# A change to a kernel

A Trainium2 kernel in raw Bass. Each change is traced through the code before it is run; then its result is given, and at the end why.

## The inputs

From the reference program:

~~~python
kernel_name = 'mk_adj_seq_d2_adj_128_4e14c1'
~~~

The reference program's inputs, by name, type and shape:

~~~text
x: float32 [8, 2048, 128]
adj: float32 [8, 2048, 2048]
L0_gnn_W1: float32 [128, 128]
L0_gnn_b1: float32 [128]
L0_gnn_W2: float32 [128, 128]
L0_gnn_b2: float32 [128]
L0_gnn_W3: float32 [128, 128]
L0_gnn_b3: float32 [128]
L1_gnn_W_w: float32 [128, 128]
L1_gnn_W_b: float32 [128]
L1_gnn_A: float32 [128, 128]
L1_gnn_gate_w: float32 [256, 1]
L1_gnn_gate_b: float32 [1]
~~~

## The kernel

This version passes the check below.

~~~python
from contextlib import ExitStack
import concourse.bass as bass
from concourse import mybir
ALU = mybir.AluOpType
ACT = mybir.ActivationFunctionType
F32 = mybir.dt.float32
F32R = mybir.dt.float32r
BF16 = mybir.dt.bfloat16
AX_X = mybir.AxisListType.X
P = 128
N = 2048
Q = 4
C = 32
T = N // P
G = 4
TG = T // G
CH = N // G
L = 3
EPS = 1e-6
NEG = -9000000000000000.0
LOWEST = -3.4e38
END_AT = (17, 19, 21, 23, 25, 27)
ROWS_AT = (12, 13, 15, 16, 19, 21)
W1G = P + 1
GROUPS = [(t, min(t + 3, T)) for t in range(0, T, 3)]
NG = len(GROUPS)
OUT_PARTS = ((0, 3), (3, NG))
NU = L * T * 2
HALF = N // 2
ROWS = 256
NB = ROWS // C
NV = (N // ROWS) * G
PER_J = N // ROWS
NSTG = 3
RINGC = 3
DEG_PARTS = 4
PART = N // DEG_PARTS
DEG_UNITS = DEG_PARTS * T
SHARED = (0, 1, T - 2, T - 1)
def unit_order():
    order = []
    for layer in range(L):
        order += [(layer, t, h) for t in range(T - 2) for h in range(2)]
        order += [(layer, t, h) for h in range(2) for t in (T - 2, T - 1)]
    return order
UNITS = unit_order()
UL = NU // L
ON_POOL = [u % 2 == 1 if u < UL else u % UL < 4 or u % 12 in (1, 3, 6, 8, 11) for u in range(NU)]
HI_ON_DVE = [ON_POOL[u] and u >= UL and u % UL >= 4 for u in range(NU)]
POOL_PER_GRAPH = sum(ON_POOL)
DVE_PER_GRAPH = NU - POOL_PER_GRAPH
HI_DVE_PER_GRAPH = sum(HI_ON_DVE)
HI_ACT_PER_GRAPH = NU - HI_DVE_PER_GRAPH
BIAS_AT = (2 * UL + 8, 2 * UL + 14, 2 * UL + 20, 2 * UL + 24)
SUM_AT = [u for u in range(UL, NU) if 2 <= u % UL < UL - 4]
SUMMED_BY = {u: DEG_UNITS * (i + 1) // len(SUM_AT) for i, u in enumerate(SUM_AT)}
TURNS = {t: (2 * (t - TG), 2 * (t - TG) + 1) for t in range(TG, T - 2)}
TURNS[T - 1] = tuple(range(2 * (T - 2 - TG), 25))
TURNS_LATE = TURNS[T - 1][2:]
X_AFTER = 23
TURN_AT = (1, 3, 5, 7, 9, 11, 13)
RING3 = 19
BUFFER = [(1, 2, 0)[u % 3] if u < RING3 else (1, 2, 0, 3)[u % 4] for u in range(NU)]
def before(u):
    return max((v for v in range(u) if BUFFER[v] == BUFFER[u]), default=None)
def count(u, chosen):
    return sum(1 for v in range(u + 1) if chosen[v])
def last_unit(layer, t):
    return max(u for u, (l, s, _) in enumerate(UNITS) if l == layer and s == t)
def chunk_done(layer, g):
    return max(u for u, (l, _, h) in enumerate(UNITS) if l == layer and h == g // 2)
def stage_count(v, slot):
    return sum(1 for w in range(v + 1) if w % NSTG == slot)
STAGES = [stage_count(NV - 1, s) for s in range(NSTG)]
def gnn_kernel(nc, x, adj, W1, b1, W2, b2, W3, b3, W_w, W_b, A, gate_w, gate_b, out):
    B = x.shape[0]
    nc.disable_value_cache = True
    with ExitStack() as ctx:
        def sem(name):
            return ctx.enter_context(nc.semaphore(name))
        base = (nc.sbuf_base + 63) // 64 * 64
        top = [base]
        def place(nbytes):
            at = top[0]
            top[0] += (nbytes + 31) // 32 * 32
            assert top[0] <= nc.sbuf_usable_end
            return at
        def sb(name, shape, dt, offset):
            return nc.alloc_sbuf_tensor_at(name, shape, dt, offset=offset)
        adj_t = sb("adj_t", [P, T, N], F32, place(T * N * 4))
        blk = [place(N * 4) for _ in range(4)]
        ring0 = place(RINGC * N * 4)
        feat = sb("feat", [P, T, P], F32, blk[0])
        deg_rows = sb("deg_rows", [P, DEG_PARTS, PART], F32, blk[1])
        xs_hi = sb("xs_hi", [P, T, P], F32R, blk[2])
        xs_lo = sb("xs_lo", [P, T, P], F32R, blk[3])
        ut_lo = sb("ut_lo", [P, T, P], F32R, blk[0])
        ht_hi = sb("ht_hi", [P, N], F32R, blk[1])
        ht_lo = sb("ht_lo", [P, N], F32R, blk[2])
        ut_hi = sb("ut_hi", [P, T, P], F32R, blk[3])
        gathered = sb("gathered", [P, T, P], F32, blk[1])
        prob = [sb(f"prob{s}", [P, N], F32, ring0 + s * N * 4) for s in range(RINGC)]
        x4_t = sb("x4_t", [P, T, P], F32, ring0 + 1 * N * 4)
        h_rows = sb("h_rows", [P, T, P], F32, ring0 + 2 * N * 4)
        stage0 = place(NSTG * NB * P * 4)
        stage = [sb(f"stage{s}", [P, NB, P], F32, stage0 + s * NB * P * 4) for s in range(NSTG)]
        pieces = [ring0 + s * N * 4 for s in range(RINGC)] + [stage0]
        a_hi = [sb(f"a_hi{s}", [P, Q, 2 * P], F32R, at) for s, at in enumerate(pieces)]
        a_lo = [sb(f"a_lo{s}", [P, Q, 2 * P], F32R, at + HALF * 4) for s, at in enumerate(pieces)]
        pair0, pair1 = place(CH * 4), place(CH * 4)
        z_sb = [sb("z_sb0", [P, CH], F32, pair0), sb("z_sb1", [P, CH], F32, pair1)]
        x4_back = [sb("x4_back0", [P, CH], F32, pair0), sb("x4_back1", [P, CH], F32, pair1)]
        mask = [sb("mask0", [P, HALF], BF16, pair0), sb("mask1", [P, HALF], BF16, pair1)]
        h_in = [sb(f"h_in{s}", [P, P], F32, place(P * 4)) for s in range(2)]
        ones = sb("ones", [P, P], F32, top[0] - 2 * P * 4)
        diag = sb("diag", [P, Q, C], F32, top[0] - P * 4)
        h_norm = [sb(f"h_norm{s}", [P, P], F32, place(P * 4)) for s in range(2)]
        w_sb = sb("w_sb", [P, L, P], F32, place(L * P * 4))
        ww_g = sb("ww_g", [P, W1G], F32, place(W1G * 4))
        sw_t = sb("sw_t", [P, P], F32, place(P * 4))
        ident_g = sb("ident_g", [P, W1G], F32, place(W1G * 4))
        ident, ww_t = ident_g[:, 0:P], ww_g[:, 0:P]
        bias = sb("bias", [P, L + 1, P], F32, place((L + 1) * P * 4))
        columns = sb("columns", [P, 14 + 10 * T], F32, place((14 + 10 * T) * 4))
        taken = [0]
        def cols(n):
            taken[0] += n
            return columns[:, taken[0] - n:taken[0]]
        wb_col = cols(2)
        gb = cols(1)
        deg_part = cols(DEG_PARTS * T).rearrange("p (t h) -> p t h", h=DEG_PARTS)
        deg, root, newton, dinv = cols(T), cols(T), cols(T), cols(T)
        top_half, top_full, neg_top, total, inv_total = ([cols(1), cols(1)] for _ in range(5))
        coef_x, coef = cols(T), cols(T)
        warm = cols(1)
        raw_ww = sb("raw_ww", [P, P], F32, ring0)
        raw_a = sb("raw_a", [P, P], F32, ring0 + P * 4)
        a_sym = sb("a_sym", [P, P], F32, ring0 + 2 * P * 4)
        ps_all = ctx.enter_context(nc.psum_tensor("ps_z", [P, N], F32))
        ps_z = [ps_all[:, g * CH:(g + 1) * CH] for g in range(G)]
        ps_e = ctx.enter_context(nc.psum_tensor("ps_e", [P, N], F32))
        def bank(g):
            return ps_e[:, g * CH:(g + 1) * CH]
        x4_dram = nc.dram_tensor("x4_dram", (P, N), F32, kind="Internal").ap()
        h_dram = nc.dram_tensor("h_dram", (P, N), F32, kind="Internal").ap()
        s_const = sem("s_const")
        s_ident0, s_ident = sem("s_ident0"), sem("s_ident")
        s_wt, s_sym, s_wc, s_sw, s_swc = sem("s_wt"), sem("s_sym"), sem("s_wc"), sem("s_sw"), sem("s_swc")
        s_x = [sem(f"s_x{i}") for i in range(2)]
        s_rows = [sem(f"s_rows{s}") for s in range(DEG_PARTS)]
        s_deg = sem("s_deg")
        s_degadd = sem("s_degadd")
        s_dsum, s_root, s_newton, s_dinv = sem("s_dsum"), sem("s_root"), sem("s_newton"), sem("s_dinv")
        s_stage = [sem(f"s_stage{s}") for s in range(NSTG)]
        s_turned = sem("s_turned")
        s_hi_act, s_hi_dve = sem("s_hi_act"), sem("s_hi_dve")
        s_lo_dve, s_lo_pool = sem("s_lo_dve"), sem("s_lo_pool")
        s_unit = sem("s_unit")
        s_zsb, s_zw, s_affine, s_h = sem("s_zsb"), sem("s_zw"), sem("s_affine"), sem("s_h")
        s_hb = sem("s_hb")
        s_xhi, s_xlo = sem("s_xhi"), sem("s_xlo")
        s_spill = [sem(f"s_spill{g}") for g in range(G)]
        s_xt, s_xtc = sem("s_xt"), sem("s_xtc")
        s_ht, s_hthi, s_htlo = sem("s_ht"), sem("s_hthi"), sem("s_htlo")
        s_ut, s_uthi, s_utlo = sem("s_ut"), sem("s_uthi"), sem("s_utlo")
        s_hr, s_hrc, s_hrb = sem("s_hr"), sem("s_hrc"), sem("s_hrb")
        s_hspill = [sem(f"s_hspill{i}") for i in range(NG)]
        s_e = sem("s_e")
        s_mask, s_top, s_neg = sem("s_mask"), sem("s_top"), sem("s_neg")
        s_exp, s_prob, s_prob_dve = sem("s_exp"), sem("s_prob"), sem("s_prob_dve")
        s_inv, s_hnorm = sem("s_inv"), sem("s_hnorm")
        s_hin = [sem(f"s_hin{s}") for s in range(2)]
        s_pv = sem("s_pv")
        s_rel_act, s_rel_dve = sem("s_rel_act"), sem("s_rel_dve")
        s_coef, s_gt, s_minus = sem("s_coef"), sem("s_gt"), sem("s_minus")
        s_back = [sem(f"s_back{s}") for s in range(2)]
        s_diff = sem("s_diff")
        s_out = sem("s_out")
        s_ones, s_degp, s_newton0 = sem("s_ones"), sem("s_degp"), sem("s_newton0")
        s_met_dve, s_met_sp = sem("s_met_dve"), sem("s_met_sp")
        def natural(ap, g):
            return ap.rearrange("p (q g x) -> p g q x", q=Q, g=G)[:, g]
        def chunk_of_unit(buf, g):
            return buf[:, :, (g % 2) * P:(g % 2 + 1) * P]
        def half_columns(t, h):
            return adj_t[:, t].rearrange("p (q h x) -> p h q x", q=Q, h=2)[:, h]
        def by_tile(ap):
            return ap.rearrange("p (q s c) -> p q s c", q=Q, s=TG)
        def tile_major(ap):
            return ap.rearrange("p (s q c) -> p q s c", q=Q, s=TG)
        def by_quadrant(ap):
            return ap.rearrange("p (q x) -> p q x", q=Q)
        def tiles(buf, g):
            return buf[:, g * TG:(g + 1) * TG].rearrange("p s f -> p (s f)")
        def node_rows(dram, quadrant, t0, t1):
            per = N // Q
            return dram[quadrant * per + t0 * C:quadrant * per + t1 * C].rearrange("(t c) f -> c t f", c=C)
        def group(bank_ap, n):
            wide = bank_ap[:, 0:n * W1G].rearrange("p (s f) -> p s f", f=W1G)
            return wide[:, :, 0:P], bank_ap[:, P:n * W1G:W1G]
        bias_in = [b1, b2, b3, W_b]
        N_CONST = 5 + len(bias_in) + 4
        def settle(eng, passed):
            eng.sem_inc(passed, 1)
        OUT_INC = 16 * Q * len(OUT_PARTS)
        def load_x(sp, b, half):
            t0, t1 = half * T // 2, (half + 1) * T // 2
            for q in range(Q):
                sp.dma_start(feat[q * C:(q + 1) * C, t0:t1], node_rows(x[b], q, t0, t1)).then_inc(s_x[half], 16)
        def load_rows(sp, b):
            for d in range(DEG_UNITS):
                t, h = d // DEG_PARTS, d % DEG_PARTS
                if t > 0:
                    sp.wait_ge(s_deg, DEG_UNITS * b + d - DEG_PARTS + 1)
                sp.dma_start(deg_rows[:, h], adj[b + 1, t * P:(t + 1) * P, h * PART:(h + 1) * PART]
                             ).then_inc(s_rows[h], 16)
        def load_stage(sp, b, k, v, first=False):
            if v >= NSTG or not first:
                sp.wait_ge(s_turned, NV * k + max(v - NSTG + 1, 0))
            J, r = v // (N // ROWS), v % (N // ROWS)
            for q in range(Q):
                col = q * (N // Q) + J * P
                src = adj[b, r * ROWS:(r + 1) * ROWS, col:col + P].rearrange("(n c) j -> c n j", c=C)
                sp.dma_start(stage[v % NSTG][q * C:(q + 1) * C], src).then_inc(s_stage[v % NSTG], 16)
        def sync_end(sp, b):
            sp.wait_ge(s_top, 2 * T * b + 2 * T)
            for i, (t0, t1) in enumerate(GROUPS):
                if i >= 2:
                    sp.wait_ge(s_diff, NG * b + i - 1)
                sp.dma_start(x4_back[i % 2][:, 0:(t1 - t0) * P], x4_dram[:, t0 * P:t1 * P]).then_inc(s_back[i % 2], 16)
            for i0, i1 in OUT_PARTS:
                sp.wait_ge(s_diff, NG * b + i1)
                t0, t1 = GROUPS[i0][0], GROUPS[i1 - 1][1]
                for q in range(Q):
                    sp.dma_start(node_rows(out[b], q, t0, t1), gathered[q * C:(q + 1) * C, t0:t1]).then_inc(s_out, 16)
            sp.wait_ge(s_out, OUT_INC * b + OUT_INC)
        def sync_layers(sp, b, end, more):
            if end:
                sync_end(sp, b - 1)
            if more:
                load_rows(sp, b)
            for g in range(G):
                sp.wait_ge(s_h, 12 * b + 2 * G + g + 1)
                sp.dma_start(x4_dram[:, g * CH:(g + 1) * CH], tiles(feat, g)).then_inc(s_spill[g], 16)
            for i, (t0, t1) in enumerate(GROUPS):
                sp.wait_ge(s_hrb, NG * b + i + 1)
                sp.dma_start(h_dram[:, t0 * P:t1 * P],
                             h_rows[:, t0:t1].rearrange("p t f -> p (t f)")).then_inc(s_hspill[i], 16)
        def sync_attention(sp, b, more):
            if more:
                for v in range(NV):
                    load_stage(sp, b + 1, b + 1, v)
                    if v == 2 * (T // 2 + 2 - TG):
                        sp.wait_ge(s_e, 2 * T * b + T)
                        load_x(sp, b + 1, 0)
                    if v == X_AFTER:
                        sp.wait_ge(s_e, 2 * T * b + 2 * T)
                        load_x(sp, b + 1, 1)
            settle(sp, s_met_sp)
        def sum_rows(act, b, d):
            t, h = d // DEG_PARTS, d % DEG_PARTS
            act.wait_ge(s_rows[h], 16 * T * b + 16 * (t + 1))
            nc.scalar.activation(deg_rows[:, h], deg_rows[:, h], ACT.Copy,
                                 accum_out=deg_part[:, t, h:h + 1]).then_inc(s_deg, 1)
        def degree_root(act, k):
            act.wait_ge(s_dsum, k + 1)
            nc.scalar.activation(root[:], deg[:], ACT.Sqrt).then_inc(s_root, 1)
        def split_x(act, b, end, layer, t):
            if layer == 0 and t % (T // 2) == 0:
                act.wait_ge(s_x[t // (T // 2)], 16 * Q * b + 16 * Q)
            if layer == 0 and t == 0:
                act.wait_ge(s_dinv, b + 1)
                if end:
                    act.wait_ge(s_e, 2 * T * b)
            elif layer > 0:
                act.wait_ge(s_h, 12 * b + (layer - 1) * G + t // TG + 1)
                act.wait_ge(s_unit, NU * b + last_unit(layer - 1, t) + 1)
            nc.scalar.activation(xs_hi[:, t], feat[:, t], ACT.Copy, scale=dinv[:, t:t + 1]).then_inc(s_xhi, 1)
        def wait_buffer(eng, b, end, u):
            layer, t, _ = UNITS[u]
            if before(u) is not None:
                eng.wait_ge(s_unit, NU * b + before(u) + 1)
            elif BUFFER[u] < RINGC and end:
                eng.wait_ge(s_pv, T * b - RINGC + 1 + u)
            if layer == 0:
                eng.wait_ge(s_turned, NV * b + (NV if BUFFER[u] == RINGC else PER_J * (t // TG) + PER_J))
        def make_hi(act, b, end, u):
            layer, t, h = UNITS[u]
            wait_buffer(act, b, end, u)
            nc.scalar.activation(a_hi[BUFFER[u]][:], half_columns(t, h), ACT.Copy).then_inc(s_hi_act, 1)
        def move_z(act, b, end, layer, g):
            i = layer * G + g
            act.wait_ge(s_unit, NU * b + chunk_done(layer, g) + 1)
            if i == 0 and end:
                act.wait_ge(s_diff, NG * b)
            if i >= 2:
                act.wait_ge(s_zw, 12 * b + i - 1)
            nc.scalar.activation(tile_major(z_sb[g % 2][:]), by_tile(ps_z[g]), ACT.Copy).then_inc(s_zsb, 1)
        def scalar_end(act, b):
            act.wait_ge(s_pv, T * b + T)
            for g in range(0, G, 2):
                nc.scalar.activation(tile_major(tiles(gathered, g)), by_tile(ps_z[g]), ACT.Relu).then_inc(s_rel_act, 1)
        def scalar_layers(act, b, end, more):
            summed = 0
            for u in range(NU):
                layer, since = UNITS[u][0], u % UL
                if layer == 0:
                    if since == 0:
                        split_x(act, b, end, 0, 0)
                    if since == 2:
                        if end:
                            scalar_end(act, b - 1)
                    if 2 <= since < T + 1:
                        split_x(act, b, end, 0, since - 1)
                else:
                    if since == 1:
                        move_z(act, b, end, layer - 1, 0)
                        move_z(act, b, end, layer - 1, 1)
                    if since == 3:
                        split_x(act, b, end, layer, 0)
                        move_z(act, b, end, layer - 1, 2)
                        move_z(act, b, end, layer - 1, 3)
                    if since == 4:
                        for t in range(1, TG):
                            split_x(act, b, end, layer, t)
                    if 0 <= since - 6 < T - TG:
                        split_x(act, b, end, layer, since - 6 + TG)
                if not HI_ON_DVE[u]:
                    make_hi(act, b, end, u)
                while more and summed < SUMMED_BY.get(u, 0):
                    sum_rows(act, b, summed)
                    summed += 1
            for g in range(G):
                move_z(act, b, end, L - 1, g)
            def transposed(g):
                act.wait_ge(s_xt, G * b + g + 1)
                nc.scalar.activation(tiles(x4_t, g), ps_z[g], ACT.Copy).then_inc(s_xtc, 1)
            def h_transposed(g):
                act.wait_ge(s_ht, G * b + g + 1)
                if g == 0 and not more:
                    act.wait_ge(s_out, OUT_INC * b)
                nc.scalar.activation(natural(ht_hi[:], g), by_quadrant(bank(g)), ACT.Identity,
                                     bias=wb_col[:, 0:1]).then_inc(s_hthi, 1)
            transposed(0)
            for g in range(G):
                if g + 1 < G:
                    transposed(g + 1)
                h_transposed(g)
                act.wait_ge(s_ut, G * b + g + 1)
                nc.scalar.activation(tiles(ut_hi, g), ps_z[g][:], ACT.Identity,
                                     bias=wb_col[:, 1:2]).then_inc(s_uthi, 1)
        def scalar_attention(act, b, more):
            def load_h(t):
                act.wait_ge(s_hspill[t // 3], 16 * b + 16)
                if t >= 3:
                    act.wait_ge(s_hnorm, T * b + t - 1)
                act.dma_start(h_in[t % 2][:], h_dram[:, t * P:(t + 1) * P]).then_inc(s_hin[t % 2], 16)
            def normalize(t):
                if t > 0:
                    act.wait_ge(s_hin[t % 2], 16 * (T // 2 - 1 + t % 2) * b + 16 * ((t + 1) // 2))
                act.wait_ge(s_inv, T * b + t + 1)
                if t == 0:
                    act.wait_ge(s_hrb, NG * b + 1)
                if t >= 2:
                    act.wait_ge(s_pv, T * b + t - 1)
                nc.scalar.activation(h_norm[t % 2][:], h_rows[:, 0] if t == 0 else h_in[t % 2][:], ACT.Copy,
                                     scale=inv_total[t % 2][:]).then_inc(s_hnorm, 1)
                if 0 < t and t + 2 < T:
                    load_h(t + 2)
            if more:
                degree_root(act, b + 1)
                nc.scalar.activation(warm[:], wb_col[:, 0:1], ACT.Exp)
            for i, (t0, t1) in enumerate(GROUPS):
                act.wait_ge(s_hr, NG * b + i + 1)
                rows, gates = group(ps_z[i % G], t1 - t0)
                nc.scalar.activation(h_rows[:, t0:t1], rows, ACT.Copy)
                nc.scalar.activation(coef_x[:, t0:t1], gates, ACT.Copy).then_inc(s_hrc, 1)
            for t in range(T):
                act.wait_ge(s_top, 2 * T * b + 2 * t + 2)
                if t >= 2:
                    act.wait_ge(s_exp, T * b + t - 1)
                nc.scalar.activation(neg_top[t % 2][:], top_full[t % 2][:], ACT.Copy,
                                     scale=-1.0).then_inc(s_neg, 1)
                act.wait_ge(s_neg, T * b + t + 1)
                if t >= 2:
                    act.wait_ge(s_inv, T * b + t - 1)
                nc.scalar.activation(prob[t % RINGC][:], prob[t % RINGC][:], ACT.Exp, bias=neg_top[t % 2][:],
                                     accum_out=total[t % 2][:]).then_inc(s_exp, 1)
                normalize(t)
                if t == 0:
                    load_h(1)
                    load_h(2)
        def turn(dve, k, v):
            J, r = v // (N // ROWS), v % (N // ROWS)
            slot = v % NSTG
            dve.wait_ge(s_stage[slot], 16 * Q * (STAGES[slot] * k + stage_count(v, slot)))
            dst = adj_t[:, J * TG:(J + 1) * TG, r * ROWS:(r + 1) * ROWS].rearrange("p t (n r) -> p t n r", r=C)
            src = stage[slot][:].rearrange("p n (t c) -> p t n c", t=TG)
            nc.vector.transpose(dst, src).then_inc(s_turned, 1)
        def degrees(dve, b):
            dve.wait_ge(s_deg, DEG_UNITS * b + DEG_UNITS)
            nc.vector.scalar_tensor_tensor(out=deg[:], in0=deg_part[:, :, 0], scalar=EPS, in1=deg_part[:, :, 1],
                                           op0=ALU.add, op1=ALU.add).then_inc(s_degadd, 1)
            nc.vector.tensor_tensor(newton[:], deg_part[:, :, 2], deg_part[:, :, 3], ALU.add).then_inc(s_degadd, 1)
            dve.wait_ge(s_degadd, 2 * b + 2)
            nc.vector.tensor_tensor(deg[:], deg[:], newton[:], ALU.add).then_inc(s_dsum, 1)
        def first_degrees(dve):
            dve.wait_ge(s_degp, 1)
            dve.wait_ge(s_ident, 1)
            row = ps_all[:].rearrange("p (q t c) -> p t q c", q=Q, c=C)
            for t in range(T):
                if t > 0:
                    dve.wait_ge(s_newton0, t)
                nc.vector.tensor_tensor_reduce(
                    out=diag[:], in0=row[:, t], in1=ident.rearrange("p (q c) -> p q c", q=Q), scale=1.0,
                    scalar=EPS, op0=ALU.mult, op1=ALU.add, accum_out=deg[:, t:t + 1]).then_inc(s_newton0, 1)
            dve.wait_ge(s_newton0, T)
            dve.sem_inc(s_dsum, 1)
        def inverse_root(dve, k, by_node):
            dve.wait_ge(s_root, k + 1)
            nc.vector.reciprocal(root[:], root[:]).then_inc(s_newton, 1)
            dve.wait_ge(s_newton, 4 * k + 1)
            nc.vector.tensor_tensor(newton[:], root[:], root[:], ALU.mult).then_inc(s_newton, 1)
            dve.wait_ge(s_newton, 4 * k + 2)
            nc.vector.tensor_tensor(newton[:], newton[:], deg[:], ALU.mult).then_inc(s_newton, 1)
            dve.wait_ge(s_newton, 4 * k + 3)
            nc.vector.tensor_scalar(newton[:], newton[:], -0.5, 1.5, ALU.mult, ALU.add).then_inc(s_newton, 1)
            dve.wait_ge(s_newton, 4 * k + 4)
            if by_node:
                for q in range(Q):
                    for s in range(TG):
                        src = slice(s * C, (s + 1) * C), slice(q * G, (q + 1) * G)
                        last = nc.vector.tensor_tensor(dinv[q * C:(q + 1) * C, s:T:TG], newton[src], root[src], ALU.mult)
                last.then_inc(s_dinv, 1)
            else:
                nc.vector.tensor_tensor(dinv[:], newton[:], root[:], ALU.mult).then_inc(s_dinv, 1)
        def split_x_lo(dve, b, layer, t):
            dve.wait_ge(s_xhi, L * T * b + layer * T + t + 1)
            nc.vector.scalar_tensor_tensor(out=xs_lo[:, t], in0=feat[:, t], scalar=dinv[:, t:t + 1],
                                           in1=xs_hi[:, t].bitcast(F32), op0=ALU.mult,
                                           op1=ALU.subtract).then_inc(s_xlo, 1)
        def make_hi_dve(dve, b, end, u):
            _, t, h = UNITS[u]
            wait_buffer(dve, b, end, u)
            nc.vector.tensor_copy(a_hi[BUFFER[u]][:], half_columns(t, h)).then_inc(s_hi_dve, 1)
        def make_lo(eng, ops, b, u, signal):
            _, t, h = UNITS[u]
            if HI_ON_DVE[u]:
                eng.wait_ge(s_hi_dve, HI_DVE_PER_GRAPH * b + count(u, HI_ON_DVE))
            else:
                eng.wait_ge(s_hi_act, HI_ACT_PER_GRAPH * b + u + 1 - count(u, HI_ON_DVE))
            ops.tensor_tensor(a_lo[BUFFER[u]][:], half_columns(t, h), a_hi[BUFFER[u]][:].bitcast(F32),
                              ALU.subtract).then_inc(signal, 1)
        def epilogue(dve, b, layer, g):
            i = 12 * b + layer * G + g
            dve.wait_ge(s_zw, i + 1)
            if layer == L - 1:
                dve.wait_ge(s_hb, G * b + g + 1)
                for s in range(TG):
                    t = g * TG + s
                    last = nc.vector.scalar_tensor_tensor(out=feat[:, t], in0=bank(g)[:, s * P:(s + 1) * P],
                                                          scalar=dinv[:, t:t + 1], in1=feat[:, t],
                                                          op0=ALU.mult, op1=ALU.add)
                last.then_inc(s_h, 1)
                return
            for s in range(TG):
                t = g * TG + s
                yp = bank(g)[:, s * P:(s + 1) * P]
                last = nc.vector.scalar_tensor_tensor(out=yp, in0=yp, scalar=dinv[:, t:t + 1],
                                                      in1=bias[:, layer], op0=ALU.mult, op1=ALU.add)
            last.then_inc(s_affine, 1)
            dve.wait_ge(s_affine, (L - 1) * G * b + layer * G + g + 1)
            nc.vector.scalar_tensor_tensor(out=tiles(feat, g), in0=bank(g), scalar=0.0, in1=tiles(feat, g),
                                           op0=ALU.max, op1=ALU.add).then_inc(s_h, 1)
        def end_group(dve, b, i):
            t0, t1 = GROUPS[i]
            n = t1 - t0
            dve.wait_ge(s_gt, NG * b + i + 1)
            rows, gates = group(bank(i % G), n)
            nc.vector.scalar_tensor_tensor(out=coef[:, t0:t1], in0=gates, scalar=gb[:], in1=coef_x[:, t0:t1],
                                           op0=ALU.add, op1=ALU.add).then_inc(s_coef, 1)
            dve.wait_ge(s_back[i % 2], 16 * (NG // 2) * b + 16 * (i // 2 + 1))
            back = x4_back[i % 2][:, 0:n * P].rearrange("p (s f) -> p s f", f=P)
            nc.vector.tensor_tensor(back, back, rows, ALU.subtract).then_inc(s_minus, 1)
            dve.wait_ge(s_coef, NG * b + i + 1)
            dve.wait_ge(s_minus, NG * b + i + 1)
            for s in range(n):
                last = nc.vector.scalar_tensor_tensor(out=gathered[:, t0 + s], in0=back[:, s],
                                                      scalar=coef[:, t0 + s:t0 + s + 1], in1=rows[:, s],
                                                      op0=ALU.mult, op1=ALU.add)
            last.then_inc(s_diff, 1)
        def relu_gathered(dve, b):
            dve.wait_ge(s_pv, T * b + T)
            for g in range(1, G, 2):
                for s in range(TG):
                    last = nc.vector.tensor_scalar(
                        gathered[:, g * TG + s].rearrange("p (q c) -> p q c", q=Q),
                        ps_z[g].rearrange("p (q s c) -> p s q c", q=Q, s=TG)[:, s], 0.0, None, ALU.max)
                last.then_inc(s_rel_dve, 1)
        def vector_end(dve, b):
            relu_gathered(dve, b)
            for i in range(NG):
                end_group(dve, b, i)
        def vector_layers(dve, b, end, more):
            for u in range(NU):
                layer, since = UNITS[u][0], u % UL
                if layer == 0:
                    if since == 0:
                        split_x_lo(dve, b, 0, 0)
                    if since == 1:
                        if end:
                            relu_gathered(dve, b - 1)
                    if 1 <= since < T:
                        split_x_lo(dve, b, 0, since)
                    if end and since in TURN_AT:
                        turn(dve, b, NV - len(TURN_AT) + TURN_AT.index(since))
                    if end and since in END_AT:
                        end_group(dve, b - 1, END_AT.index(since))
                else:
                    if since == 0:
                        epilogue(dve, b, layer - 1, 0)
                        split_x_lo(dve, b, layer, 0)
                        epilogue(dve, b, layer - 1, 1)
                        for t in range(1, TG):
                            split_x_lo(dve, b, layer, t)
                        epilogue(dve, b, layer - 1, 2)
                    if since == 5:
                        epilogue(dve, b, layer - 1, 3)
                    if 0 <= since - 6 < T - TG:
                        split_x_lo(dve, b, layer, since - 6 + TG)
                if u + 1 < NU and HI_ON_DVE[u + 1]:
                    make_hi_dve(dve, b, end, u + 1)
                if not ON_POOL[u]:
                    make_lo(dve, nc.vector, b, u, s_lo_dve)
            for g in range(G):
                epilogue(dve, b, L - 1, g)
            if more:
                degrees(dve, b)
            for g in range(G):
                dve.wait_ge(s_hthi, G * b + g + 1)
                nc.vector.scalar_tensor_tensor(
                    out=natural(ht_lo[:], g), in0=by_quadrant(bank(g)), scalar=wb_col[:, 0:1],
                    in1=natural(ht_hi[:], g).bitcast(F32),
                    op0=ALU.add, op1=ALU.subtract).then_inc(s_htlo, 1)
                dve.wait_ge(s_uthi, G * b + g + 1)
                dve.wait_ge(s_spill[g], 16 * b + 16)
                nc.vector.scalar_tensor_tensor(out=tiles(ut_lo, g), in0=ps_z[g], scalar=wb_col[:, 1:2],
                                               in1=tiles(ut_hi, g).bitcast(F32), op0=ALU.add,
                                               op1=ALU.subtract).then_inc(s_utlo, 1)
        def vector_attention(dve, b, more):
            def inverse_total(t):
                dve.wait_ge(s_exp, T * b + t + 1)
                if t >= 2:
                    dve.wait_ge(s_hnorm, T * b + t - 1)
                nc.vector.reciprocal(inv_total[t % 2][:], total[t % 2][:]).then_inc(s_inv, 1)
            def make_mask(t, h):
                if t > 0:
                    dve.wait_ge(s_top, 2 * T * b + 2 * t + h - 1)
                else:
                    dve.wait_ge(s_zw, 12 * (b + 1) - 1 + h)
                nc.vector.tensor_scalar(mask[h][:], adj_t[:, t, h * HALF:(h + 1) * HALF], 0.0, NEG, ALU.is_le,
                                        ALU.mult).then_inc(s_mask, 1)
            def mask_scores(t, h):
                cols = slice(h * HALF, (h + 1) * HALF)
                dve.wait_ge(s_mask, 2 * T * b + 2 * t + h + 1)
                dve.wait_ge(s_e, 2 * T * b + 2 * t + h + 1)
                if h == 1:
                    dve.wait_ge(s_top, 2 * T * b + 2 * t + 1)
                settle(dve, s_met_dve)
                nc.vector.tensor_tensor_reduce(
                    out=prob[t % RINGC][:, cols], in0=ps_e[:, cols], in1=mask[h][:], scale=1.0,
                    scalar=LOWEST if h == 0 else top_half[t % 2][:], op0=ALU.add, op1=ALU.max,
                    accum_out=(top_half if h == 0 else top_full)[t % 2][:]).then_inc(s_top, 1)
            def end_exp(t):
                inverse_total(t)
                if t in SHARED:
                    nc.vector.tensor_tensor(prob[t % RINGC][:, HALF:], prob[t % RINGC][:, HALF:],
                                            adj_t[:, t, HALF:], ALU.mult).then_inc(s_prob_dve, 1)
            def turn_next(v):
                if v % PER_J == 0:
                    dve.wait_ge(s_prob, T * b + TG * (v // PER_J) + TG)
                turn(dve, b + 1, v)
            late = [t for t in range(T - 1) if not more or t < TG or t == T - 2]
            make_mask(0, 0)
            make_mask(0, 1)
            for t in range(T):
                if t == 2:
                    for i in range(NG):
                        dve.wait_ge(s_hspill[i], 16 * b + 16)
                    dve.wait_ge(s_hnorm, T * b + 1)
                if t == 1:
                    dve.wait_ge(s_hr, NG * b + NG)
                if t >= RINGC:
                    dve.wait_ge(s_pv, T * b + t - RINGC + 1)
                if t >= 2:
                    dve.wait_ge(s_neg, T * b + t - 1)
                mask_scores(t, 0)
                mask_scores(t, 1)
                if t - 1 in late:
                    end_exp(t - 1)
                stagings = [v for v in TURNS.get(t, ()) if v not in TURNS_LATE] if more else []
                for h in range(2):
                    if t + 1 < T:
                        make_mask(t + 1, h)
                    for v in stagings[h:h + 1]:
                        turn_next(v)
                if more and t == 1:
                    inverse_root(dve, b + 1, True)
                if t not in late:
                    end_exp(t)
            if more:
                for v in TURNS_LATE:
                    turn_next(v)
        def gather_unit(pe, b, end, u):
            layer, t, h = UNITS[u]
            if h == 0:
                pe.wait_ge(s_xlo, L * T * b + layer * T + t + 1)
            if t == 0 and layer > 0:
                pe.wait_ge(s_zsb, 12 * b + (layer - 1) * G + 2 * h + 2)
            elif t == 0 and end:
                pe.wait_ge(s_rel_act, 2 * b - 1 + h)
                pe.wait_ge(s_rel_dve, 2 * b - 1 + h)
            if ON_POOL[u]:
                pe.wait_ge(s_lo_pool, POOL_PER_GRAPH * b + count(u, ON_POOL))
            else:
                pe.wait_ge(s_lo_dve, DVE_PER_GRAPH * b + u + 1 - count(u, ON_POOL))
            hi, lo = a_hi[BUFFER[u]], a_lo[BUFFER[u]]
            pair = (2 * h, 2 * h + 1)
            for g in pair:
                nc.tensor.matmul(ps_z[g], xs_lo[:, t], chunk_of_unit(hi, g), start=t == 0, stop=False)
            for g in pair:
                nc.tensor.matmul(ps_z[g], xs_hi[:, t], chunk_of_unit(hi, g), start=False, stop=False)
            for g in pair:
                last = nc.tensor.matmul(ps_z[g], xs_hi[:, t], chunk_of_unit(lo, g), start=False,
                                        stop=t == T - 1)
            last.then_inc(s_unit, 1)
        def weight_z(pe, b, end, layer, g):
            pe.wait_ge(s_zsb, 12 * b + layer * G + g + 1)
            if layer > 0:
                pe.wait_ge(s_h, 12 * b + (layer - 1) * G + g + 1)
            elif end and g == 0:
                pe.wait_ge(s_diff, NG * b)
            for s in range(TG):
                last = nc.tensor.matmul(bank(g)[:, s * P:(s + 1) * P], z_sb[g % 2][:, s * P:(s + 1) * P],
                                        w_sb[:, layer], start=True, stop=True)
            last.then_inc(s_zw, 1)
        def rows_of_gathered(pe, b, i):
            t0, t1 = GROUPS[i]
            if i == 0:
                pe.wait_ge(s_rel_act, 2 * b + 2)
                pe.wait_ge(s_rel_dve, 2 * b + 2)
                pe.wait_ge(s_top, 2 * T * b + 2 * T)
            if i >= G:
                pe.wait_ge(s_diff, NG * b + i - G + 1)
            for s in range(t1 - t0):
                last = nc.tensor.matmul(bank(i % G)[:, s * W1G:(s + 1) * W1G], gathered[:, t0 + s], ident_g[:],
                                        start=True, stop=True)
            last.then_inc(s_gt, 1)
        def tensor_end(pe, b):
            for i in range(NG):
                rows_of_gathered(pe, b, i)
        def tensor_layers(pe, b, end, more):
            for u in range(NU):
                layer, since = UNITS[u][0], u % UL
                if since == UL - 1:
                    weight_z(pe, b, end, layer, 0)
                    weight_z(pe, b, end, layer, 1)
                gather_unit(pe, b, end, u)
                if since == UL - 1 and layer < L - 1:
                    weight_z(pe, b, end, layer, 2)
                    weight_z(pe, b, end, layer, 3)
                if end and u in ROWS_AT:
                    rows_of_gathered(pe, b - 1, ROWS_AT.index(u))
            def transpose_x(g):
                pe.wait_ge(s_h, 12 * b + 2 * G + g + 1)
                for s in range(TG):
                    last = nc.tensor.transpose(ps_z[g][:, s * P:(s + 1) * P], feat[:, g * TG + s], ident)
                last.then_inc(s_xt, 1)
            weight_z(pe, b, end, L - 1, 2)
            transpose_x(0)
            weight_z(pe, b, end, L - 1, 3)
            for g in range(G):
                if g + 1 < G:
                    transpose_x(g + 1)
                pe.wait_ge(s_xtc, G * b + g + 1)
                nc.tensor.matmul(bank(g), ww_t, tile_major(tiles(x4_t, g)), start=True, stop=True).then_inc(s_ht, 1)
                nc.tensor.matmul(ps_z[g], sw_t[:], tiles(x4_t, g), start=True, stop=True).then_inc(s_ut, 1)
        def tensor_attention(pe, b, more):
            def rows_of_h(i):
                t0, t1 = GROUPS[i]
                if i < G:
                    pe.wait_ge(s_utlo, G * b + i + 1)
                else:
                    pe.wait_ge(s_hrc, NG * b + i - G + 1)
                for s in range(t1 - t0):
                    last = nc.tensor.matmul(ps_z[i % G][:, s * W1G:(s + 1) * W1G], x4_t[:, t0 + s], ww_g[:],
                                            start=True, stop=True)
                last.then_inc(s_hr, 1)
            def scores(t):
                if t % TG == 0:
                    pe.wait_ge(s_utlo, G * b + t // TG + 1)
                if t == 0:
                    pe.wait_ge(s_htlo, G * b + G)
                for h in range(2):
                    if t > 0:
                        pe.wait_ge(s_top, 2 * T * b + 2 * t - 1 + h)
                    banks = (2 * h, 2 * h + 1)
                    for g in banks:
                        nc.tensor.matmul(bank(g), ut_lo[:, t], ht_hi[:, g * CH:(g + 1) * CH], start=True, stop=False)
                    for g in banks:
                        nc.tensor.matmul(bank(g), ut_hi[:, t], ht_hi[:, g * CH:(g + 1) * CH], start=False, stop=False)
                    for g in banks:
                        last = nc.tensor.matmul(bank(g), ut_hi[:, t], ht_lo[:, g * CH:(g + 1) * CH],
                                                start=False, stop=True)
                    last.then_inc(s_e, 1)
            def gather(t):
                if t == 0:
                    pe.wait_ge(s_hrc, NG * b + NG)
                pe.wait_ge(s_prob, T * b + t + 1)
                if t in SHARED:
                    pe.wait_ge(s_prob_dve, len(SHARED) * b + SHARED.index(t) + 1)
                pe.wait_ge(s_hnorm, T * b + t + 1)
                for g in range(G):
                    last = nc.tensor.matmul(ps_z[g], h_norm[t % 2][:], natural(prob[t % RINGC][:], g),
                                            start=t == 0, stop=t == T - 1)
                last.then_inc(s_pv, 1)
            scores(0)
            for i in range(NG):
                rows_of_h(i)
            scores(1)
            for t in range(T):
                if t + 2 < T:
                    scores(t + 2)
                gather(t)
        def pool_layers(pool, b, end, more):
            for u in range(NU):
                if ON_POOL[u]:
                    make_lo(pool, nc.gpsimd, b, u, s_lo_pool)
                if u in BIAS_AT:
                    g = BIAS_AT.index(u)
                    pool.wait_ge(s_xlo, L * T * b + (L - 1) * T + (g + 1) * TG)
                    h = feat[:, g * TG:(g + 1) * TG]
                    nc.gpsimd.tensor_tensor(h, h, bias[:, L - 1:L].broadcast_to([P, TG, P]), ALU.add).then_inc(s_hb, 1)
        def pool_attention(pool, b, more):
            for i, (t0, t1) in enumerate(GROUPS):
                pool.wait_ge(s_hrc, NG * b + i + 1)
                r = h_rows[:, t0:t1]
                nc.gpsimd.tensor_tensor(r, r, bias[:, L:L + 1].broadcast_to([P, t1 - t0, P]), ALU.add).then_inc(s_hrb, 1)
            for t in range(T):
                pool.wait_ge(s_exp, T * b + t + 1)
                cols = slice(0, HALF if t in SHARED else N)
                r = prob[t % RINGC][:, cols]
                nc.gpsimd.tensor_tensor(r, r, adj_t[:, t, cols], ALU.mult).then_inc(s_prob, 1)
        def graphs(eng, layers, attention, end):
            layers(eng, 0, False, True)
            with eng.Fori(0, B - 2) as b:
                attention(eng, b, True)
                layers(eng, b + 1, True, True)
            attention(eng, B - 2, True)
            layers(eng, B - 1, True, False)
            attention(eng, B - 1, False)
            if end is not None:
                end(eng, B - 1)
        block = ctx.enter_context(nc.Block())
        @block.sync
        def _(sp):
            sp.dma_start(raw_ww[:], W_w).then_inc(s_const, 16)
            sp.dma_start(raw_a[:], A).then_inc(s_const, 16)
            for i, w in enumerate((W1, W2, W3)):
                sp.dma_start(w_sb[:, i], w).then_inc(s_const, 16)
            for i, row in enumerate(bias_in):
                sp.dma_start(bias[:, i], row.partition_broadcast(P)).then_inc(s_const, 16)
            sp.dma_start(wb_col[:, 0:1], W_b.rearrange("(p o) -> p o", o=1)).then_inc(s_const, 16)
            sp.dma_start(ww_g[:, P:W1G], gate_w[0:P]).then_inc(s_const, 16)
            sp.dma_start(ident_g[:, P:W1G], gate_w[P:2 * P]).then_inc(s_const, 16)
            sp.dma_start(gb[:], gate_b.partition_broadcast(P)).then_inc(s_const, 16)
            load_x(sp, 0, 0)
            load_x(sp, 0, 1)
            for v in range(NV):
                load_stage(sp, 0, 0, v, first=True)
            graphs(sp, sync_layers, sync_attention, sync_end)
        @block.scalar
        def _(act):
            degree_root(act, 0)
            graphs(act, scalar_layers, scalar_attention, scalar_end)
        @block.gpsimd
        def _(pool):
            nc.gpsimd.memset(ones[:], 1.0).then_inc(s_ones, 1)
            nc.gpsimd.memset(ident, 0.0).then_inc(s_ident0, 1)
            pool.wait_ge(s_ident0, 1)
            nc.gpsimd.affine_select(out=ident, in_=ident, compare_op=ALU.not_equal, fill=1.0, base=0,
                                    pattern=[[-1, P]], channel_multiplier=1).then_inc(s_ident, 1)
            graphs(pool, pool_layers, pool_attention, None)
        @block.vector
        def _(dve):
            dve.wait_ge(s_wt, 1)
            nc.vector.tensor_copy(ww_t, bank(0)[:, 0:P]).then_inc(s_wc, 1)
            nc.vector.tensor_tensor(a_sym[:], bank(0)[:, P:2 * P], raw_a[:], ALU.add).then_inc(s_sym, 1)
            dve.wait_ge(s_sw, 1)
            nc.vector.tensor_copy(sw_t[:], bank(1)[:, 0:P]).then_inc(s_swc, 1)
            nc.vector.tensor_copy(wb_col[:, 1:2], bank(1)[:, P:P + 1]).then_inc(s_swc, 1)
            for v in range(NV):
                turn(dve, 0, v)
            first_degrees(dve)
            inverse_root(dve, 0, False)
            graphs(dve, vector_layers, vector_attention, vector_end)
        @block.tensor
        def _(pe):
            pe.wait_ge(s_const, 16 * N_CONST)
            pe.wait_ge(s_ident, 1)
            nc.tensor.transpose(bank(0)[:, 0:P], raw_ww[:], ident)
            nc.tensor.transpose(bank(0)[:, P:2 * P], raw_a[:], ident).then_inc(s_wt, 1)
            pe.wait_ge(s_sym, 1)
            nc.tensor.matmul(bank(1)[:, 0:P], raw_ww[:], a_sym[:], start=True, stop=True)
            nc.tensor.matmul(bank(1)[:, P:P + 1], a_sym[:], wb_col[:, 0:1], start=True,
                             stop=True).then_inc(s_sw, 1)
            pe.wait_ge(s_swc, 2)
            pe.wait_ge(s_ones, 1)
            for t in range(T):
                if t % TG == 0:
                    pe.wait_ge(s_turned, PER_J * (t // TG + 1))
                for g in range(G):
                    last = nc.tensor.matmul(ps_z[g], ones[:], adj_t[:, t, g * CH:(g + 1) * CH],
                                            start=t == 0, stop=t == T - 1)
            last.then_inc(s_degp, 1)
            graphs(pe, tensor_layers, tensor_attention, tensor_end)
_INS = ["x", "adj", "L0_gnn_W1", "L0_gnn_b1", "L0_gnn_W2", "L0_gnn_b2", "L0_gnn_W3", "L0_gnn_b3",
        "L1_gnn_W_w", "L1_gnn_W_b", "L1_gnn_A", "L1_gnn_gate_w", "L1_gnn_gate_b"]
def kernel(**inputs):
    import numpy as _np
    import concourse.bacc as _bacc
    from concourse import mybir as _mybir
    from concourse.bass_utils import run_bass_kernel_spmd as _run
    nc = _bacc.Bacc("TRN2", target_bir_lowering=False, num_devices=1)
    arrays, args = {}, []
    for name in _INS:
        a = _np.ascontiguousarray(inputs[name])
        arrays[f"in_{name}_dram"] = a
        args.append(nc.dram_tensor(f"in_{name}_dram", a.shape, _mybir.dt.from_np(a.dtype), kind="ExternalInput").ap())
    shape = inputs["x"].shape
    args.append(nc.dram_tensor("out_0_dram", shape, _mybir.dt.float32, kind="ExternalOutput").ap())
    gnn_kernel(nc, *args)
    r = _run(nc, [arrays], core_ids=[0])
    return r.results[0]["out_0_dram"]
~~~

## The check

Each version is built for the chip and then run in the instruction-level simulator with its race detector on. The run must end, and the outputs must be finite and agree with the reference within bounds. A version can fail by a data race, a semaphore race, a deadlock, NaN or inf, wrong values, a read of memory that it has not written, or a refusal by the build. The simulator fills memory that was never written with NaN and refuses most reads of bytes that still belong to an earlier tile.

## Change 1, to the kernel above

~~~diff
--- before.py
+++ after.py
@@ -36,7 +36,7 @@
 DEG_PARTS = 4
 PART = N // DEG_PARTS
 DEG_UNITS = DEG_PARTS * T
-SHARED = (0, 1, T - 2, T - 1)
+SHARED = (0, 1, 2, 3, T - 2, T - 1)
 def unit_order():
     order = []
     for layer in range(L):
@@ -54,6 +54,8 @@
 BIAS_AT = (2 * UL + 8, 2 * UL + 14, 2 * UL + 20, 2 * UL + 24)
 SUM_AT = [u for u in range(UL, NU) if 2 <= u % UL < UL - 4]
 SUMMED_BY = {u: DEG_UNITS * (i + 1) // len(SUM_AT) for i, u in enumerate(SUM_AT)}
+NEWTON_AT = 5
+NEWTON = 5
 TURNS = {t: (2 * (t - TG), 2 * (t - TG) + 1) for t in range(TG, T - 2)}
 TURNS[T - 1] = tuple(range(2 * (T - 2 - TG), 25))
 TURNS_LATE = TURNS[T - 1][2:]
@@ -262,6 +264,13 @@
             act.wait_ge(s_rows[h], 16 * T * b + 16 * (t + 1))
             nc.scalar.activation(deg_rows[:, h], deg_rows[:, h], ACT.Copy,
                                  accum_out=deg_part[:, t, h:h + 1]).then_inc(s_deg, 1)
+        def dinv_by_node(act, k, q):
+            act.wait_ge(s_newton, NEWTON * k + NEWTON)
+            for s in range(TG):
+                last = nc.scalar.activation(dinv[q * C:(q + 1) * C, s:T:TG],
+                                            newton[s * C:(s + 1) * C, q * G:(q + 1) * G], ACT.Copy)
+            if q == Q - 1:
+                last.then_inc(s_dinv, 1)
         def degree_root(act, k):
             act.wait_ge(s_dsum, k + 1)
             nc.scalar.activation(root[:], deg[:], ACT.Sqrt).then_inc(s_root, 1)
@@ -390,6 +399,8 @@
                 if t == 0:
                     load_h(1)
                     load_h(2)
+                if more and 0 <= t - NEWTON_AT - NEWTON < Q:
+                    dinv_by_node(act, b + 1, t - NEWTON_AT - NEWTON)
         def turn(dve, k, v):
             J, r = v // (N // ROWS), v % (N // ROWS)
             slot = v % NSTG
@@ -416,24 +427,20 @@
                     scalar=EPS, op0=ALU.mult, op1=ALU.add, accum_out=deg[:, t:t + 1]).then_inc(s_newton0, 1)
             dve.wait_ge(s_newton0, T)
             dve.sem_inc(s_dsum, 1)
-        def inverse_root(dve, k, by_node):
-            dve.wait_ge(s_root, k + 1)
-            nc.vector.reciprocal(root[:], root[:]).then_inc(s_newton, 1)
-            dve.wait_ge(s_newton, 4 * k + 1)
-            nc.vector.tensor_tensor(newton[:], root[:], root[:], ALU.mult).then_inc(s_newton, 1)
-            dve.wait_ge(s_newton, 4 * k + 2)
-            nc.vector.tensor_tensor(newton[:], newton[:], deg[:], ALU.mult).then_inc(s_newton, 1)
-            dve.wait_ge(s_newton, 4 * k + 3)
-            nc.vector.tensor_scalar(newton[:], newton[:], -0.5, 1.5, ALU.mult, ALU.add).then_inc(s_newton, 1)
-            dve.wait_ge(s_newton, 4 * k + 4)
-            if by_node:
-                for q in range(Q):
-                    for s in range(TG):
-                        src = slice(s * C, (s + 1) * C), slice(q * G, (q + 1) * G)
-                        last = nc.vector.tensor_tensor(dinv[q * C:(q + 1) * C, s:T:TG], newton[src], root[src], ALU.mult)
-                last.then_inc(s_dinv, 1)
+        def newton_step(dve, k, i):
+            if i == 0:
+                dve.wait_ge(s_root, k + 1)
+                nc.vector.reciprocal(root[:], root[:]).then_inc(s_newton, 1)
+                return
+            dve.wait_ge(s_newton, NEWTON * k + i)
+            if i == 1:
+                nc.vector.tensor_tensor(newton[:], root[:], root[:], ALU.mult).then_inc(s_newton, 1)
+            elif i == 2:
+                nc.vector.tensor_tensor(newton[:], newton[:], deg[:], ALU.mult).then_inc(s_newton, 1)
+            elif i == 3:
+                nc.vector.tensor_scalar(newton[:], newton[:], -0.5, 1.5, ALU.mult, ALU.add).then_inc(s_newton, 1)
             else:
-                nc.vector.tensor_tensor(dinv[:], newton[:], root[:], ALU.mult).then_inc(s_dinv, 1)
+                nc.vector.tensor_tensor(newton[:], newton[:], root[:], ALU.mult).then_inc(s_newton, 1)
         def split_x_lo(dve, b, layer, t):
             dve.wait_ge(s_xhi, L * T * b + layer * T + t + 1)
             nc.vector.scalar_tensor_tensor(out=xs_lo[:, t], in0=feat[:, t], scalar=dinv[:, t:t + 1],
@@ -604,8 +611,8 @@
                         make_mask(t + 1, h)
                     for v in stagings[h:h + 1]:
                         turn_next(v)
-                if more and t == 1:
-                    inverse_root(dve, b + 1, True)
+                if more and 0 <= t - NEWTON_AT < NEWTON:
+                    newton_step(dve, b + 1, t - NEWTON_AT)
                 if t not in late:
                     end_exp(t)
             if more:
@@ -782,6 +789,8 @@
         @block.scalar
         def _(act):
             degree_root(act, 0)
+            act.wait_ge(s_newton, NEWTON)
+            nc.scalar.activation(dinv[:], newton[:], ACT.Copy).then_inc(s_dinv, 1)
             graphs(act, scalar_layers, scalar_attention, scalar_end)
         @block.gpsimd
         def _(pool):
@@ -802,7 +811,8 @@
             for v in range(NV):
                 turn(dve, 0, v)
             first_degrees(dve)
-            inverse_root(dve, 0, False)
+            for i in range(NEWTON):
+                newton_step(dve, 0, i)
             graphs(dve, vector_layers, vector_attention, vector_end)
         @block.tensor
         def _(pe):
~~~

### Trace

**1. Hunks.**
- `SHARED` gains 2 and 3. It decides the DVE/Pool split of the `prob` multiply, the wait counts on `s_prob_dve`, and the Pool column range.
- `NEWTON_AT = 5` and `NEWTON = 5` are new.
- `dinv_by_node` is new on the scalar engine. It waits on `s_newton`, reads `newton`, writes `dinv`, and increments `s_dinv`.
- The `scalar_attention` loop calls it at t = 10..13.
- `inverse_root` becomes `newton_step`, with five increments of `s_newton` per graph. The last product now goes to `newton`, not `dinv`.
- `vector_attention` runs one step at each of t = 5..9 instead of the whole chain at t = 1.
- The scalar prologue waits for `s_newton` 5 and copies `newton` to `dinv`. The vector prologue runs five steps.

**2. `SHARED`: do counts and order agree?** DVE increments `s_prob_dve` in `end_exp(t)`. With `more`, `late` is 0,1,2,3,14. So `end_exp(2)` runs at trip 3, `end_exp(3)` at trip 4, and `end_exp(14)` and then `end_exp(15)` at trip 15. That gives 0,1,2,3,14,15, the tuple's order. Without `more`, `late` is 0..14 and the order is the same. PE waits for `len(SHARED) * b + SHARED.index(t) + 1`: for t = 2 it is 6b+3, for t = 3 it is 6b+4, for t = 14 it is 6b+5, and for t = 15 it is 6b+6. Six increments per graph match.

**3. `SHARED`: do both writers cover the row once?** For t = 2, Pool multiplies `slice(0, HALF)` and DVE multiplies `HALF:` of `prob[2]`. Both wait for `s_exp` 16b+3, Pool directly and DVE through `inverse_total`. The ranges are disjoint and together cover 2048 columns. `gather(2)` waits for both signals. `s_prob` still rises once per tile.

**4. Can DVE's new read of `adj_t` tiles 2 and 3 meet a turn that overwrites them?** `turn_next` waits only on Pool's `s_prob`, which no longer covers columns 1024..2047 of tiles 2 and 3. The J = 0 turns are v = 0..7, at trips 4..7 in pairs. `end_exp(3)` is issued at trip 4, before `turn_next(0)`. Turns 0..3 write columns 0..1023, which DVE's new multiply does not read. The first turn into the upper half is v = 4, at trip 6. Before it, `mask_scores(6)` waits for `s_pv` at `T*b + 6 - RINGC + 1` = 16b+4. That is `gather(3)`, which itself waited for `s_prob_dve` 6b+4. The reads have therefore completed by semaphore, without relying on engine order.

**5. Does the later multiply make a cycle?** `gather(2)` now needs `end_exp(2)` at DVE trip 3, after `mask_scores(3)`. That needs `s_pv` 16b+1 and `s_e` from `scores(3)`, which PE issues at its trip 1 before `gather(1)`. `gather(1)` needs DVE trip 2 only. `gather(3)` needs DVE trip 4, whose `mask_scores(4)` needs `gather(1)` and `scores(4)`, issued before `gather(2)`. Trip 5 needs `gather(2)`. Every dependency points back. `turn_next(0)` at trip 4 needs Pool's tile 3, hence `exp(3)`, which needs `mask_scores(3)` and earlier releases of the ring.

**6. `s_newton` counts.** Prologue, k = 0: step 0 gives 1, and steps 1..4 wait for 1..4, giving 5. Scalar waits for `NEWTON` = 5. For k = 1 the semaphore starts at 5: step 0 raises it to 6, step 1 waits for 5+1 = 6, step 4 waits for 9 and gives 10, and `dinv_by_node` waits for 10. For general k the total is 5k+5. Only DVE increments it, and every later step waits for its predecessor. No wait can be met by the wrong increment.

**7. Values.** Steps 0..3 are the old arithmetic. Step 4 sets `newton = newton * root`, waiting for step 3. The copy scatter uses the same slices as the removed `by_node` code: output `dinv[q*C:(q+1)*C, s:T:TG]`, input `newton[s*C:(s+1)*C, q*G:(q+1)*G]`, both [32, 4]. At q = 3, s = 3 the output columns are 3,7,11,15 of partitions 96..127. All 16 pairs are visited: q = 0 at t = 10, q = 3 at t = 13. For k = 0 the full copy replaces the full product.

**8. Is the scalar copy legal?** Its one SBUF input and its output start at different multiples of 32 on 32 partitions. The Trainium skill's page on SBUF says a compute operand takes its partitions from dim 0, stepping one row; both operands obey that, and the dim 1 step of four elements is an ordinary stride. Nothing there demands equal input and output starts for ScalarE. The removed DVE form also moved between quadrants, but that settles only DVE. The two-SBUF-input quadrant hazard does not arise with one input.

**9. `newton` overwritten while scalar still reads it?** The next writer is `degrees(dve, b+1)`, at the end of layers. Scalar's last read increments `s_dinv`; `split_x` tile 0 of graph b+1 waits for `s_dinv` at (b+1)+1, then increments `s_xhi`, for which DVE waits in `split_x_lo`. The chain is closed. The q = 0..2 copies carry no increment. They precede the signalling copy on the same queue, which the PSUM page calls strict FIFO for ScalarE, and the increment fires when that last copy completes. In graph 0 the same path passes through `s_dinv` 1.

**10. `dinv`, new writer.** Old readers in graph b are the scalar splits, `split_x_lo`, and the layer-2 `epilogue`. Each epilogue increments `s_h`; `transpose_x` waits for it and `transposed(3)` waits for `s_xt`, so scalar has seen all of them before attention starts. New readers on DVE come after `s_xhi`, hence after `s_dinv`. DVE's epilogues of graph b+1 follow later still. First use in graph 0: `split_x` waits for `s_dinv` 1, incremented by the full copy.

**11. `root` and `deg` held longer.** `degree_root(b+1)` writes `root` at the start of attention, and step 0 waits for `s_root` k+1 at trip 5. Step 2 reads `deg` at trip 7. Their next writes are in the next graph's `degrees` and `degree_root`, after scalar saw 5k+5. The `degrees` use of `newton` as scratch precedes `s_dsum`, before step 1 rewrites it.

**12. Scalar stalls.** At trip 10 scalar waits for step 4, issued by DVE at trip 9 ahead of `end_exp(9)`. By then scalar has passed `s_top` for t = 10, later in DVE order than step 4. Steps at trips 5..9 wait only on `s_root` and their own chain. No cycle exists. Without `more` none of this runs, and `dinv` for B-1 was made in the preceding attention.

**13. Weighing.** No fault survives. The riskiest new access is DVE's read of the upper half of `adj_t` tile 3 against `turn(4)`, closed by `dve.wait_ge(s_pv, T * b + t - RINGC + 1)` at t = 6. A residual doubt is the quadrant-shifting scalar copy. The forecast is a pass.

Verdict before the run: it passes the check (chance of passing: 93 in 100).

### Result

The version passed the check.

## Why change 1 passed

A near version failed with a data race:

~~~text
RaceCondition: Serialization hazard (Pool instruction with Q7 core 0 reading SBUF partitions 32-47 then Pool instruction with Q7 core 2 reading SBUF partitions 32-47): the earlier instruction is Pool instruction #85 and engine Pool is only synchronized with Pool instructions through #71 when the current instruction issues; two Q7 cores both reading, or both writing, the same 16 SBUF partitions at the same time can corrupt data and hang the Pool engine (seen on trn2 hardware). Make the Pool engine wait for the earlier instruction's completion before it issues the current one.
Earlier instruction:
[cut]
~~~

From that version to this one (the hunks that bear on the fault; 5 others are left out):

~~~diff
--- before.py
+++ after.py
@@ -263,4 +265,11 @@
             nc.scalar.activation(deg_rows[:, h], deg_rows[:, h], ACT.Copy,
                                  accum_out=deg_part[:, t, h:h + 1]).then_inc(s_deg, 1)
+        def dinv_by_node(act, k, q):
+            act.wait_ge(s_newton, NEWTON * k + NEWTON)
+            for s in range(TG):
+                last = nc.scalar.activation(dinv[q * C:(q + 1) * C, s:T:TG],
+                                            newton[s * C:(s + 1) * C, q * G:(q + 1) * G], ACT.Copy)
+            if q == Q - 1:
+                last.then_inc(s_dinv, 1)
         def degree_root(act, k):
             act.wait_ge(s_dsum, k + 1)
@@ -391,4 +400,6 @@
                     load_h(1)
                     load_h(2)
+                if more and 0 <= t - NEWTON_AT - NEWTON < Q:
+                    dinv_by_node(act, b + 1, t - NEWTON_AT - NEWTON)
         def turn(dve, k, v):
             J, r = v // (N // ROWS), v % (N // ROWS)
@@ -417,25 +428,18 @@
             dve.wait_ge(s_newton0, T)
             dve.sem_inc(s_dsum, 1)
-        def inverse_root(dve, k):
-            dve.wait_ge(s_root, k + 1)
-            nc.vector.reciprocal(root[:], root[:]).then_inc(s_newton, 1)
-        def newton_step(eng, ops, k, by_node):
-            eng.wait_ge(s_newton, 4 * k + 1)
-            ops.tensor_tensor(newton[:], root[:], root[:], ALU.mult).then_inc(s_newton, 1)
-            eng.wait_ge(s_newton, 4 * k + 2)
-            ops.tensor_tensor(newton[:], newton[:], deg[:], ALU.mult).then_inc(s_newton, 1)
-            eng.wait_ge(s_newton, 4 * k + 3)
-            if by_node:
-                settle(eng, s_met_pool)
-            ops.tensor_scalar(newton[:], newton[:], -0.5, 1.5, ALU.mult, ALU.add).then_inc(s_newton, 1)
-            eng.wait_ge(s_newton, 4 * k + 4)
-            if by_node:
-                for q in range(Q):
-                    for s in range(TG):
-                        src = slice(s * C, (s + 1) * C), slice(q * G, (q + 1) * G)
-                        last = ops.tensor_tensor(dinv[q * C:(q + 1) * C, s:T:TG], newton[src], root[src], ALU.mult)
-                last.then_inc(s_dinv, 1)
+        def newton_step(dve, k, i):
+            if i == 0:
+                dve.wait_ge(s_root, k + 1)
+                nc.vector.reciprocal(root[:], root[:]).then_inc(s_newton, 1)
+                return
+            dve.wait_ge(s_newton, NEWTON * k + i)
+            if i == 1:
+                nc.vector.tensor_tensor(newton[:], root[:], root[:], ALU.mult).then_inc(s_newton, 1)
+            elif i == 2:
+                nc.vector.tensor_tensor(newton[:], newton[:], deg[:], ALU.mult).then_inc(s_newton, 1)
+            elif i == 3:
+                nc.vector.tensor_scalar(newton[:], newton[:], -0.5, 1.5, ALU.mult, ALU.add).then_inc(s_newton, 1)
             else:
-                ops.tensor_tensor(dinv[:], newton[:], root[:], ALU.mult).then_inc(s_dinv, 1)
+                nc.vector.tensor_tensor(newton[:], newton[:], root[:], ALU.mult).then_inc(s_newton, 1)
         def split_x_lo(dve, b, layer, t):
             dve.wait_ge(s_xhi, L * T * b + layer * T + t + 1)
@@ -755,6 +759,4 @@
                 r = prob[t % RINGC][:, cols]
                 nc.gpsimd.tensor_tensor(r, r, adj_t[:, t, cols], ALU.mult).then_inc(s_prob, 1)
-                if more and t == 1:
-                    newton_step(pool, nc.gpsimd, b + 1, True)
         def graphs(eng, layers, attention, end):
             layers(eng, 0, False, True)
~~~

The riskiest piece is the by-node scatter of `dinv`. Its input starts at partition `s * C`, and where it runs decides the case.

In the near version Pool ran it, through the removed `newton_step(pool, nc.gpsimd, b + 1, True)`. Q7 cores count from the operand's start, so a 32-partition read at s = 1 gives core 0 partitions 32-47. A 128-partition Pool instruction starting at 0 gives them to core 2. The next such one is likely the multiply of `prob` at t = 2. It waits for `s_exp`, which says nothing about the scatter. If ids run consecutively and #71 is the `tensor_scalar` awaited through `4 * k + 4`, #85 is the read at q = 3, s = 1. The pair is likely, since the message is cut. The rule is the message's: two Q7 cores must not read the same 16 partitions unordered.

Here `dinv_by_node` issues the scatter through `nc.scalar.activation`, so ScalarE, not the Q7 cores, does those reads. All remaining Pool operands cover 128 partitions from 0, so each core keeps its partitions. The kernel before the change was protected by `nc.vector.tensor_tensor` in `inverse_root`. The other new order, of `newton`, is kept by `act.wait_ge(s_newton, NEWTON * k + NEWTON)`.

The trace in hindsight. The forecast was right. Steps 4, 6 and 9 decided it: turn 4 comes after `s_pv` 16b+4, the `s_newton` counts close at 5k+5, and `newton` is rewritten only after `s_xhi`.

Step 8 is false in "start at different multiples of 32": in four of the 16 copies, where q = s, both start at the same partition. Step 10 is false in naming only "the layer-2 `epilogue`" as the epilogue reader: the epilogues of layers 0 and 1 also read `dinv[:, t:t + 1]`; each of them ends in `s_h` too, so the order holds.

The pass settles that the build and simulator accept the quadrant-shifting ScalarE copy; on a chip it was not run. No step rested on left-out lines.

To carry over. When small per-quadrant work moves between engines, check for Pool whether any operand starts off partition 0 beside full-height Pool instructions without a wait on completion; for the engine that takes the work, recount the semaphore handoff.
